# A change to a kernel

A Trainium2 kernel in raw Bass. Each change is traced through the code before it is run; then its result is given, and at the end why.

## The inputs

From the reference program:

~~~python
kernel_name = 'mk_seq_postln_d1_jaxref_r4_0f82a4'
~~~

The reference program's inputs, by name, type and shape:

~~~text
L0_attn_x: float32 [16, 512, 256]
L0_attn_w_q: float32 [256, 256]
L0_attn_w_k: float32 [256, 256]
L0_attn_w_v: float32 [256, 256]
L0_attn_w_o: float32 [256, 256]
L0_ffn_W_base: float32 [256, 256]
L0_ffn_b_base: float32 [256]
L0_ffn_W_enc: float32 [8, 256, 64]
L0_ffn_b_enc: float32 [8, 64]
L0_ffn_W_dec: float32 [8, 64, 256]
L0_ffn_b_dec: float32 [8, 256]
L0_ffn_W_down: float32 [8, 256, 64]
L0_ffn_b_down: float32 [8, 64]
L0_ffn_W_up: float32 [8, 64, 256]
L0_ffn_b_up: float32 [8, 256]
L0_ffn_connected_idx: int32 [8]
~~~

## The kernel

This version passes the check below. Parts that the changes do not touch are left out, as marked.

~~~python
from contextlib import ExitStack
import numpy as np
import concourse.bass as bass
from concourse import mybir
ACT = mybir.ActivationFunctionType
ALU = mybir.AluOpType
AX_X = mybir.AxisListType.X
F32 = mybir.dt.float32
F32R = mybir.dt.float32r
BF16 = mybir.dt.bfloat16
I32 = mybir.dt.int32
P = 128
B, S, E = 16, 512, 256
H, HD = 16, 16
N, HE, R = 8, 64, 64
TT = S // P
EC = E // P
HC = P // HD
SLOTS = 16
GROUP = 4
KPARTS = ("hi", "hi", "mid", "hi", "lo", "mid")
QPARTS = ("hi", "mid", "hi", "lo", "hi", "mid")
PART = {"hi": 0, "mid": 1, "lo": 2}
STACK = len(KPARTS) * HD
MROWS = 2
BLOCKS = N * HE // P
GW = E + 1 + P
EPS = 1e-5
WAYS = 2
LAGS = 5
STACK_INC = 16 * 2 * len(KPARTS)
def nth(b, per, k):
    return b * per + (k + 1)
def build(nc, x, xT, wqT, wkT, wvT, woT, W_base, b_base, encT, b_enc, W_dec, decT, b_dec, b_decT,
          W_down, b_down, W_up, b_up, cidx, cosT, sinT, ident, iota, halves, out):
    with ExitStack() as ctx:
        def sb(name, shape, dt=F32):
            return ctx.enter_context(nc.sbuf_tensor(name, shape, dt))
        def psum(name, shape):
            return ctx.enter_context(nc.psum_tensor(name, shape, F32))
        def sem(name):
            return ctx.enter_context(nc.semaphore(name))
# ... lines 43 to 52 left out
        iot = sb("iot", [1, 2, N])
# ... lines 54 to 58 left out
        cidf = sb("cidf", [1, N])
# ... lines 60 to 84 left out
        lm = sb("lm", [1, 4])
        cand = sb("cand", [1, 4, N])
        idx = sb("idx", [1, 1], I32)
# ... lines 88 to 92 left out
        res2 = sb("res2", [P, TT, E])
# ... lines 94 to 102 left out
        ps_c = psum("ps_c", [P, S])
# ... lines 104 to 111 left out
        xt_in = sem("xt_in")
# ... lines 113 to 128 left out
        stat_mm = sem("stat_mm")
        loss_mm = sem("loss_mm")
        down_mm = sem("down_mm")
        fin_mm = sem("fin_mm")
# ... lines 133 to 137 left out
        stat_rd = sem("stat_rd")
        pick_st = sem("pick_st")
        mid_st = sem("mid_st")
        ylo_st = sem("ylo_st")
# ... lines 142 to 150 left out
        xhi_st = sem("xhi_st")
# ... lines 152 to 156 left out
        xlo_st = sem("xlo_st")
# ... lines 158 to 166 left out
        pr_tmp = pr[:, :, :, :].rearrange("p u j s -> p (u j s)")
        decT_tmp = pr_tmp[:, 0:EC * S].rearrange("p (c n) -> p c n", c=EC)
        wenc_tmp = pr_tmp[:, EC * S:2 * EC * S].rearrange("p (c n) -> p c n", c=EC)
        wo_tmp = pr_tmp[:, 2 * EC * S:2 * EC * S + EC * E].rearrange("p (c n) -> p c n", c=EC)
        wbase_tmp, wq_tmp, wk_tmp = (
            pr_tmp[:, 2 * EC * S + k * EC * E:2 * EC * S + (k + 1) * EC * E].rearrange(
                "p (c n) -> p c n", c=EC) for k in (1, 2, 3))
        wv_tmp = x1[:, 0:EC, 0:E]
        junk = res1[:, :, :].rearrange("p t e -> p (t e)")
        xraw = res2[:, :, :].rearrange("p (c t) e -> p c (t e)", c=EC)
        benc_tmp = midT[0:1, :]
        bdec_row = oT[0:1, :, :].rearrange("p g s -> p (g s)").rearrange("p (n e) -> p n e", n=N)
        bpart_tmp = res1[0:1, 0, :]
        bleft_tmp = res1[0:1, 2:4, :].rearrange("p t e -> p (t e)")
        def exists(b):
            return not isinstance(b, int) or 0 <= b < B
        def tok(t):
            return slice(P * t, P * (t + 1))
        def run(eng, step, setup=()):
            first, last = LAGS, B - 1
            for it in range(first):
                step(it, it % WAYS)
                if it < len(setup):
                    setup[it]()
            with eng.Fori(first, last - WAYS + 1, WAYS) as it:
                nc.disable_value_cache = True
                for w in range(WAYS):
                    eng.get_value_cache().barrier()
                    step(it + w if w else it, (first + w) % WAYS)
            nc.disable_value_cache = False
            for it in range(last, B + LAGS - 1):
                step(it, it % WAYS)
        block = ctx.enter_context(nc.Block())
        @block.sync
        def _(sp):
            n = [0]
            def wait(sem, value):
                sp.wait_ge(sem, value)
                if not isinstance(value, int):
                    sp.sem_inc(sp_passed, 1)
            def const(dst, src):
                sp.dma_start(dst, src).then_inc(const_in, 16)
                n[0] += 1
            def by_chunk(w):
                return w.rearrange("(c p) n -> p c n", p=P)
            def load_x(b):
                sp.dma_start(xraw, by_chunk(xT[b])).then_inc(xt_in, 16)
# ... lines 214 to 222 left out
            const(wenc_tmp, by_chunk(encT))
            const(iot[0:1, :, :], iota)
            const(half[:, :], halves)
            const(bdecT[:, :, :], by_chunk(b_decT))
# ... lines 227 to 233 left out
            const(wup[R + 1:R + 2, :], b_base)
            const(cand[0:1, 3, :].bitcast(I32), cidx)
            assert n[0] == CONSTS, n[0]
            def stack_chunk(b, par, c):
                wait(split, nth(b, 4, 2 * c + 1))
                if exists(b - 2):
                    wait(s_mm, nth(b - 2, 64, 32 * c + 31))
                for t in range(len(KPARTS)):
                    rows = slice(HD * t, HD * (t + 1))
                    heads = slice(HC * c, HC * (c + 1))
                    sp.dma_start(qs[rows, par, heads, :], parts[:, 0, PART[QPARTS[t]], :]
                                 ).then_inc(stack_in[c], 16)
                    sp.dma_start(ks[rows, par, heads, :], parts[:, 1, PART[KPARTS[t]], :]
                                 ).then_inc(stack_in[c], 16)
            def max_rows(b, par, c):
                wait(mt_st, nth(b, 4, 2 * c + 1))
                if exists(b - 2):
                    wait(s_mm, nth(b - 2, 64, 32 * c + 31))
                for k in range(MROWS):
                    sp.dma_start(qs[STACK + k:STACK + k + 1, par, HC * c:HC * (c + 1), :],
                                 mneg[:, k, :]).then_inc(mrow_in[c], 16)
            def store(b, j):
                wait(out_rd, nth(b, 4, 2 * j + 1))
                sp.dma_start(out[b].rearrange("(t p) e -> p t e", p=P)[:, 2 * j:2 * j + 2, :],
                             res2[:, 2 * j:2 * j + 2, :]).then_inc(out_st[j], 16)
            def adapter(b):
                wait(pick_st, nth(b, 7, 6))
                a = sp.value_load(idx[0:1, 0:1], min_val=0, max_val=N - 1)
                if exists(b - 1):
                    wait(fin_mm, nth(b - 1, 2, 1))
# ... lines 264 to 271 left out
            def step(it, par):
                b0, b1, b2, b3, b4 = it, it - 1, it - 2, it - 3, it - 4
                for s in range(SLOTS):
                    if s == 0 and exists(b3):
                        if exists(b3 - 1):
                            wait(x1_st, nth(b3 - 1, 4, 3))
                            wait(stat_rd, nth(b3 - 1, 4, 3))
                        sp.dma_start(res1[:, :, :], x[b3].rearrange("(t p) e -> p t e", p=P)
                                     ).then_inc(xres_in, 16)
                    if s == 1 and exists(b4):
                        adapter(b4)
                    if s == 4 and exists(b2):
                        max_rows(b2, par, 1)
                    if s == 5 and exists(b0):
                        stack_chunk(b0, par, 0)
                    if s == 10 and exists(b1):
                        max_rows(b1, 1 - par, 0)
                    if s in (11, 12) and exists(b4):
                        store(b4, s - 11)
                    if s == 13 and exists(b0) and exists(b0 + 1):
                        if exists(b4):
                            for j in range(2):
                                wait(out_st[j], 16 * (b4 + 1))
                        elif exists(b3):
                            wait(yt_mm, nth(b3, 2, 1))
                        elif it:
                            wait(xlo_st, nth(b0, 2, 1))
                        load_x(b0 + 1)
                    if s == 14 and exists(b0):
                        stack_chunk(b0, par, 1)
            run(sp, step)
            for j in range(2):
                wait(out_st[j], 16 * B)
        @block.gpsimd
        def _(pool):
            nc.gpsimd.memset(vs[:, :, :, :, HD:HD + 1], 1.0).then_inc(setup_pool, 1)
            pool.wait_ge(setup_pool, 1)
            nc.gpsimd.memset(mhalf[:, :], -0.5).then_inc(setup_pool, 1)
            pool.wait_ge(setup_pool, 2)
            nc.gpsimd.memset(wdn2[:, :, :, :].bitcast(F32), 0.0).then_inc(setup_pool, 1)
            pool.wait_ge(setup_pool, 3)
            def split_down(b):
                pool.wait_ge(adapter_in, 64 * (b + 1))
                if exists(b - 1):
                    pool.wait_ge(down_mm, nth(b - 1, 1, 0))
                    pool.wait_ge(wdn_st, nth(b - 1, 2, 1))
                if not isinstance(b, int):
                    pool.sem_inc(pool_passed, 1)
                nc.gpsimd.tensor_copy(wdn2[:, HI, :, 0:R], wdn[:, :, :]).then_inc(wdn_st, 1)
                pool.wait_ge(wdn_st, nth(b, 2, 0))
                nc.gpsimd.tensor_tensor(wdn2[:, LO, :, 0:R], wdn[:, :, :],
                                        wdn2[:, HI, :, 0:R].bitcast(F32),
                                        ALU.subtract).then_inc(wdn_st, 1)
            def inv_std(b, j, var, ve, rstd, done):
                pool.wait_ge(var, nth(b, 8, 4 * j + 3))
                nc.gpsimd.tensor_tensor(rstd[:, 2 * j:2 * j + 2], ve[:, 2 * j:2 * j + 2],
                                        mhalf[:, :], ALU.pow).then_inc(done, 1)
            def normalise(b, j, rready, res, mv, rstd, dst, done):
                pool.wait_ge(rready, nth(b, 2, j))
                if not isinstance(b, int):
                    pool.sem_inc(pool_passed, 1)
                for t in (2 * j, 2 * j + 1):
                    nc.gpsimd.tensor_scalar(dst[:, t, 0:E], res[:, t, :], mv[:, t, 0:1],
                                            rstd[:, t:t + 1], ALU.subtract,
                                            ALU.mult).then_inc(done, 1)
            def low_x(b, par):
                for c in range(EC):
                    pool.wait_ge(xhi_st, nth(b, 2, c))
                    nc.gpsimd.tensor_tensor(xt[:, par, LO, c, :], xraw[:, c, :],
                                            xt[:, par, HI, c, :].bitcast(F32),
                                            ALU.subtract).then_inc(xlo_st, 1)
            def rotate(b, n):
                pool.wait_ge(rope_rd, nth(b, 4, n))
                for k, (src, turn) in enumerate(((rope, cos), (rem, sin))):
                    nc.gpsimd.tensor_tensor(src[:, :], src[:, :], turn[:, :],
                                            ALU.mult).then_inc(rope_mul, 1)
                    pool.wait_ge(rope_mul, nth(b, 8, 2 * n + k))
                nc.gpsimd.tensor_tensor(rope[:, :], rope[:, :], rem[:, :],
                                        ALU.add).then_inc(rope_st, 1)
            def remainder(b, n):
                pool.wait_ge(hi_st, nth(b, 4, n))
                nc.gpsimd.tensor_tensor(rem[:, :], rope[:, :], parts[:, n % 2, 0, :],
                                        ALU.subtract).then_inc(rem_st, 1)
            def low_part(b, n):
                pool.wait_ge(mid_part_st, nth(b, 4, n))
                nc.gpsimd.tensor_tensor(parts[:, n % 2, 2, :], rem[:, :], parts[:, n % 2, 1, :],
                                        ALU.subtract).then_inc(split, 1)
            def step(it, par):
                b0, b3, b4 = it, it - 3, it - 4
                for s in range(SLOTS):
                    if s == 3 and exists(b4):
                        split_down(b4)
                    if s in (6, 7) and exists(b3):
                        j = s - 6
                        inv_std(b3, j, ln1_st, ve1, rstd1, rstd1_st)
                        if exists(b3 - 1):
                            pool.wait_ge(stat_mm, nth(b3 - 1, 4, 3))
                            pool.wait_ge(res2_st, nth(b3 - 1, 2, j))
                        normalise(b3, j, rstd1_st, res1, mv1, rstd1, x1, x1_st)
                    if s in (10, 11) and exists(b4):
                        j = s - 10
                        inv_std(b4, j, ln2_st, ve2, rstd2, rstd2_st)
                        normalise(b4, j, rstd2_st, res2, mv2, rstd2, res2, out_rd)
                    if s - 2 in ROTATE and exists(b0):
                        low_part(b0, ROTATE.index(s - 2))
                    if s - 1 in ROTATE and exists(b0):
                        remainder(b0, ROTATE.index(s - 1))
                    if s in ROTATE and exists(b0):
                        rotate(b0, ROTATE.index(s))
                    if s == SPLIT_X and exists(b0) and exists(b0 + 1):
                        low_x(b0 + 1, 1 - par)
            low_x(0, 0)
            pool.wait_ge(first_in, 16 * 4)
            run(pool, step)
        @block.scalar
        def _(act):
            def copy(dst, src, **kw):
                return nc.scalar.activation(dst, src, ACT.Copy, **kw)
            def exp(b, par, s, j):
                k = 4 * s + j
                act.wait_ge(s_mm, nth(b, 64, k))
                if s >= 2:
                    act.wait_ge(pv_mm, nth(b, 16, s - 2))
                elif exists(b - 1):
                    act.wait_ge(pv_mm, nth(b - 1, 16, 14 + s))
                nc.scalar.activation(pr[:, s % 2, j, :], ps_s[:, k % 2, :], ACT.Exp,
                                     scale=float(HD) ** -0.5).then_inc(exp_st, 1)
            def store_o(b, g):
                act.wait_ge(pv_mm, nth(b, 16, 4 * g + 3))
                if exists(b - 1):
                    act.wait_ge(ot_mm, nth(b - 1, 4, 3))
                copy(oT[:, g, :], ps_o[:, :]).then_inc(o_st, 1)
            def store_v(b, par, j):
                act.wait_ge(v_mm, nth(b, 2, j))
                if exists(b - 2):
                    act.wait_ge(pv_mm, nth(b - 2, 16, 15))
                copy(vs[:, par, 2 * j:2 * j + 2, :, 0:HD],
                     ps_a[:, :].rearrange("p (t h d) -> p t h d", t=2, h=H)).then_inc(v_st, 1)
            def store_yt(b, j):
                act.wait_ge(yt_mm, nth(b, 2, j))
                if exists(b - 1):
                    act.wait_ge(wo_mm, nth(b - 1, 2, 1))
                copy(yT[:, HI, :, 2 * P * j:2 * P * (j + 1)],
                     ps_a[:, :].rearrange("p (c s) -> p c s", c=EC)).then_inc(yt_st, 1)
            def store_x1t(b, j):
                act.wait_ge(x1t_mm, nth(b, 2, j))
                if exists(b - 1):
                    act.wait_ge(fin_mm, nth(b - 1, 2, 1))
                for c in range(EC):
                    copy(x1T[:, HI, c, 2 * P * j:2 * P * (j + 1)], ps_c[:, 2 * P * c:2 * P * (c + 1)],
                         accum_out=xsum[:, c, j:j + 1]).then_inc(x1t_st, 1)
            def store_h(b, t, bank):
                act.wait_ge(enc_mm, nth(b, 4, t))
                if exists(b - 1):
                    act.wait_ge(stat_mm, nth(b - 1, 4, 3))
                nc.scalar.activation(hh[:, t, :], bank[:, :], ACT.Relu).then_inc(h_st, 1)
            def high_x(b, par):
                act.wait_ge(xt_in, 16 * (b + 1))
                if exists(b - 2):
                    act.wait_ge(v_mm, nth(b - 2, 2, 1))
                for c in range(EC):
                    copy(xt[:, par, HI, c, :], xraw[:, c, :]).then_inc(xhi_st, 1)
            def store_qk(b, n):
                act.wait_ge(qk_mm, nth(b, 4, n))
                if n or exists(b - 1):
                    act.wait_ge(split, nth(b, 4, n - 1))
                copy(rope[:, :], ps_a[:, :])
                copy(rem[0:64, :], ps_a[64:P, :])
                copy(rem[64:P, :], ps_a[0:64, :]).then_inc(rope_rd, 1)
            def high_part(b, n):
                act.wait_ge(rope_st, nth(b, 4, n))
                if n >= 2:
                    act.wait_ge(stack_in[0], STACK_INC * (b + 1))
                elif exists(b - 1):
                    act.wait_ge(stack_in[1], STACK_INC * b)
                copy(parts[:, n % 2, 0, :], rope[:, :]).then_inc(hi_st, 1)
            def middle_part(b, n):
                act.wait_ge(rem_st, nth(b, 4, n))
                copy(parts[:, n % 2, 1, :], rem[:, :]).then_inc(mid_part_st, 1)
            def step(it, par):
                b0, b1, b2, b3 = it, it - 1, it - 2, it - 3
                for s in range(SLOTS):
                    if exists(b2):
                        exp(b2, par, s, 0)
                    if exists(b3):
                        if s == 8:
                            store_x1t(b3, 0)
                        if s in (9, 10, 11, 12):
                            store_h(b3, s - 9, ps_c if s == 11 else ps_b)
                    if exists(b2):
                        exp(b2, par, s, 1)
                    if s == 4 and exists(b3):
                        store_yt(b3, 0)
                    if s in (10, 11) and exists(b1):
                        store_v(b1, 1 - par, s - 10)
                    if s in ROTATE and exists(b0):
                        store_qk(b0, ROTATE.index(s))
                    if exists(b2):
                        exp(b2, par, s, 2)
                    if s in (4, 8, 12) and exists(b2):
                        store_o(b2, s // 4 - 1)
                    if exists(b2):
                        exp(b2, par, s, 3)
                    if s == 0 and exists(b3):
                        store_o(b3, 3)
                    if s == 5 and exists(b3):
                        store_yt(b3, 1)
                    if s == 9 and exists(b3):
                        store_x1t(b3, 1)
                    if s - 1 in ROTATE and exists(b0):
                        high_part(b0, ROTATE.index(s - 1))
                    if s - 2 in ROTATE and exists(b0):
                        middle_part(b0, ROTATE.index(s - 2))
                    if s == SPLIT_X and exists(b0) and exists(b0 + 1):
                        high_x(b0 + 1, 1 - par)
            def setup_over():
                act.wait_ge(setup_dve, SETUP_DVE)
                act.wait_ge(setup_pool, 3)
            high_x(0, 0)
            run(act, step, (lambda: None, setup_over))
        @block.vector
        def _(dve):
            n = [0]
            def setup(ins):
                ins.then_inc(setup_dve, 1)
                n[0] += 1
            def seen():
                dve.wait_ge(setup_dve, n[0])
            def split_weight(w, raw):
                setup(nc.vector.tensor_copy(w[:, HI, :, :], raw))
                seen()
                setup(nc.vector.tensor_tensor(w[:, LO, :, :], raw, w[:, HI, :, :].bitcast(F32),
                                              ALU.subtract))
# ... lines 505 to 530 left out
            seen()
            setup(nc.vector.tensor_scalar(wstat[:, :, 0:E], wdec_tmp, -2.0, None, ALU.mult))
            for m in range(BLOCKS):
                setup(nc.vector.tensor_tensor_reduce(junk[:, 0:E], wdec_tmp[:, m, :],
                                                     bdec_tmp[:, m, :], 2.0, 0.0, ALU.mult,
                                                     ALU.add, wstat[:, m, E:E + 1]))
                seen()
            for a in range(N):
                setup(nc.vector.tensor_tensor_reduce(junk[0:1, 0:E], bdec_row[:, a, :],
                                                     bdec_row[:, a, :], float(S), 0.0, ALU.mult,
                                                     ALU.add, bnorm[0:1, a:a + 1]))
                seen()
            setup(nc.vector.tensor_scalar(bdecT[:, :, :], bdecT[:, :, :], -2.0, None, ALU.mult))
            setup(nc.vector.tensor_copy(cidf[:, :], cand[0:1, 3, :].bitcast(I32)))
            dve.wait_ge(setup_pe, 1)
            for k in range(2):
# ... lines 547 to 552 left out
            def maximum(b, par, s, t):
                k = 4 * s + t
                dve.wait_ge(m_mm, nth(b, 64, k))
                if k == 0 and exists(b - 2):
                    dve.wait_ge(mt_mm, nth(b - 2, 2, 1))
                nc.vector.tensor_reduce(mx[:, par, t, s:s + 1], ps_m[:, k % 2, :], AX_X,
                                        ALU.max).then_inc(mx_rd, 1)
            def negate(b, c):
                dve.wait_ge(mt_mm, nth(b, 2, c))
                if c:
                    dve.wait_ge(mrow_in[0], 16 * MROWS * (b + 1))
                elif exists(b - 1):
                    dve.wait_ge(mrow_in[1], 16 * MROWS * b)
                nc.vector.tensor_scalar(mneg[:, 0, :], ps_a[0:HC, :], -1.0, None,
                                        ALU.mult).then_inc(mt_st, 1)
                dve.wait_ge(mt_st, nth(b, 4, 2 * c))
                nc.vector.scalar_tensor_tensor(out=mneg[:, 1, :], in0=ps_a[0:HC, :], scalar=-1.0,
                                               in1=mneg[:, 0, :], op0=ALU.mult,
                                               op1=ALU.subtract).then_inc(mt_st, 1)
            def divide(b, t):
                dve.wait_ge(ot_mm, nth(b, 4, t))
                if t or exists(b - 1):
                    dve.wait_ge(y_st, nth(b, 8, 2 * t - 1))
                v = ps_b[:, :].rearrange("p (h d) -> p h d", h=H)
                nc.vector.reciprocal(rsum[:, :], v[:, :, HD]).then_inc(y_st, 1)
                dve.wait_ge(y_st, nth(b, 8, 2 * t))
                if exists(b + 3):
                    dve.wait_ge(xlo_st, nth(b + 3, 2, 1))
                elif exists(b - 2):
                    dve.wait_ge(out_st[t // 2], 16 * (b - 1))
                nc.vector.tensor_tensor(res2[:, t, :].rearrange("p (h d) -> p h d", h=H),
                                        v[:, :, 0:HD],
                                        rsum[:, :].unsqueeze(2).to_broadcast([P, H, HD]),
                                        ALU.mult).then_inc(y_st, 1)
            def low_y(b, j):
                dve.wait_ge(yt_st, nth(b, 2, j))
                if exists(b - 1):
                    dve.wait_ge(wo_mm, nth(b - 1, 2, 1))
                cols = slice(2 * P * j, 2 * P * (j + 1))
                nc.vector.tensor_tensor(yT[:, LO, :, cols],
                                        ps_a[:, :].rearrange("p (c s) -> p c s", c=EC),
                                        yT[:, HI, :, cols].bitcast(F32),
                                        ALU.subtract).then_inc(ylo_st, 1)
            def low_x1(b, j):
                dve.wait_ge(x1t_st, nth(b, 4, 2 * j + 1))
                if exists(b - 1):
                    dve.wait_ge(fin_mm, nth(b - 1, 2, 1))
                cols = slice(2 * P * j, 2 * P * (j + 1))
                nc.vector.tensor_tensor(x1T[:, LO, :, cols],
                                        ps_c[:, :].rearrange("p (c s) -> p c s", c=EC),
                                        x1T[:, HI, :, cols].bitcast(F32),
                                        ALU.subtract).then_inc(x1lo_st, 1)
            def residual(b, j, ready, done, bank, other, res):
                dve.wait_ge(ready, nth(b, 2, j))
                tiles = slice(2 * j, 2 * j + 2)
                nc.vector.tensor_tensor(res[:, tiles, :], bank[:, :].rearrange("p (t e) -> p t e", t=2),
                                        other[:, tiles, 0:E], ALU.add).then_inc(done, 1)
            def moments(b, j, ready, done, res, bn):
                dve.wait_ge(ready, nth(b, 2, j))
                nc.vector.bn_stats(bn[:, 2 * j, :], res[:, 2 * j, :])
                nc.vector.bn_stats(bn[:, 2 * j + 1, :], res[:, 2 * j + 1, :]).then_inc(done, 1)
            def variance(b, j, done, bn, mv, ve, used):
                if exists(b - 1):
                    dve.wait_ge(used, nth(b - 1, 4, 2 * j + 1))
                dve.wait_ge(done, nth(b, 8, 4 * j))
                if not isinstance(b, int):
                    dve.sem_inc(dve_passed, 1)
                nc.vector.bn_aggr(mv[:, 2 * j, :], bn[:, 2 * j, :]).then_inc(done, 1)
                nc.vector.bn_aggr(mv[:, 2 * j + 1, :], bn[:, 2 * j + 1, :]).then_inc(done, 1)
                dve.wait_ge(done, nth(b, 8, 4 * j + 2))
                tiles = slice(2 * j, 2 * j + 2)
                nc.vector.tensor_scalar(ve[:, tiles], mv[:, tiles, 1], EPS, None,
                                        ALU.add).then_inc(done, 1)
            def add1(b, j):
                dve.wait_ge(xres_in, 16 * (b + 1))
                residual(b, j, wo_mm, res1_st, ps_b, res1, res1)
            def add2(b, j):
                if exists(b + 1):
                    dve.wait_ge(yt_mm, nth(b + 1, 2, j))
                elif exists(b - 1):
                    dve.wait_ge(out_st[j], 16 * b)
                residual(b, j, fin_mm, res2_st, ps_c, x1, res2)
            def weigh(b, m):
                dve.wait_ge(stat_mm, nth(b, 4, m))
                if m == 0 and exists(b - 1):
                    dve.wait_ge(loss_mm, nth(b - 1, 1, 0))
                if m or exists(b - 1):
                    dve.wait_ge(stat_rd, nth(b, 4, m - 1))
                bank = ps_b if m % 2 else ps_c
                nc.vector.tensor_tensor_reduce(junk[:, 0:GW], bank[:, 0:GW], wstat[:, m, :], 1.0, 0.0,
                                               ALU.mult, ALU.add,
                                               acc[:, m:m + 1]).then_inc(stat_rd, 1)
            def pick(b):
                k = [0]
                def link(ins):
                    ins.then_inc(pick_st, 1)
                    k[0] += 1
                    if k[0] < 7:
                        dve.wait_ge(pick_st, nth(b, 7, k[0] - 1))
                dve.wait_ge(loss_mm, nth(b, 1, 0))
                if exists(b - 1):
                    dve.wait_ge(adapter_in, 64 * b)
                loss = ps_c[0:1, 0:N]
                link(nc.vector.tensor_reduce(lm[:, 0:1], loss, AX_X, ALU.min))
                link(nc.vector.tensor_scalar(cand[:, 0, :], loss, lm[:, 0:1], -1000.0, ALU.is_le,
                                             ALU.mult))
                link(nc.vector.tensor_tensor(cand[:, 1, :], cand[:, 0, :], iot[:, 1, :], ALU.add))
                link(nc.vector.tensor_reduce(lm[:, 1:2], cand[:, 1, :], AX_X, ALU.min))
                link(nc.vector.tensor_scalar(cand[:, 2, :], iot[:, 0, :], lm[:, 1:2], None,
                                             ALU.is_equal))
                link(nc.vector.tensor_tensor_reduce(cand[:, 0, :], cand[:, 2, :], cidf[:, :], 1.0,
                                                    0.0, ALU.mult, ALU.add, lm[:, 2:3]))
                link(nc.vector.tensor_copy(idx[:, :], lm[:, 2:3]))
            def middle(b):
                dve.wait_ge(down_mm, nth(b, 1, 0))
                if exists(b - 1):
                    dve.wait_ge(fin_mm, nth(b - 1, 2, 1))
                nc.vector.tensor_scalar(midT[0:R, :], ps_c[0:R, :], bdn[:, 0:1], 0.0, ALU.add,
                                        ALU.max).then_inc(mid_st, 1)
            def step(it, par):
                b1, b2, b3, b4 = it - 1, it - 2, it - 3, it - 4
                for s in range(SLOTS):
                    if exists(b1):
                        maximum(b1, 1 - par, s, 0)
                    if exists(b4):
                        if s == 0:
                            weigh(b4, 3)
                        if s == 1:
                            pick(b4)
                        if s == 4:
                            dve.wait_ge(adapter_in, 64 * (b4 + 1))
                            middle(b4)
                        if s == 7:
                            add2(b4, 1)
                        if s in (10, 11):
                            moments(b4, s - 10, res2_st, ln2_st, res2, bn2)
                    if exists(b3):
                        if s in (2, 3, 5):
                            divide(b3, s - 2)
                        if s == 6:
                            add1(b3, 0)
                        if s >= 13:
                            weigh(b3, s - 13)
                    if exists(b1):
                        maximum(b1, 1 - par, s, 1)
                    if s == 4 and exists(b3):
                        divide(b3, 2)
                    if s == 5 and exists(b4):
                        add2(b4, 0)
                    if s == 6 and exists(b3):
                        moments(b3, 0, res1_st, ln1_st, res1, bn1)
                    if s == 7 and exists(b3):
                        add1(b3, 1)
                    if s in (10, 11) and exists(b4):
                        variance(b4, s - 10, ln2_st, bn2, mv2, ve2, out_rd)
                    if s == 9 and exists(b1):
                        negate(b1, 0)
                    if s == 4 and exists(b3):
                        low_y(b3, 0)
                    if s == 8 and exists(b3):
                        low_x1(b3, 0)
                    if exists(b1):
                        maximum(b1, 1 - par, s, 2)
                    if s == 3 and exists(b2):
                        negate(b2, 1)
                    if s == 6 and exists(b3):
                        variance(b3, 0, ln1_st, bn1, mv1, ve1, x1_st)
                    if s == 7 and exists(b3):
                        moments(b3, 1, res1_st, ln1_st, res1, bn1)
                    if exists(b1):
                        maximum(b1, 1 - par, s, 3)
                    if s == 5 and exists(b3):
                        low_y(b3, 1)
                    if s == 9 and exists(b3):
                        low_x1(b3, 1)
                    if s == 7 and exists(b3):
                        variance(b3, 1, ln1_st, bn1, mv1, ve1, x1_st)
            run(dve, step)
        @block.tensor
        def _(pe):
            def mm(dst, lhsT, rhs, first=True, last=True):
                return nc.tensor.matmul(dst, lhsT, rhs, start=first, stop=last,
                                        skip_group_check=True)
            def decoder_products():
                pe.wait_ge(const_in, 16 * CONSTS)
                pe.wait_ge(setup_dve, SETUP_WV)
                for m in range(BLOCKS):
                    for c in range(EC):
                        ins = mm(ps_b[:, tok(m)], decT_tmp[:, c, tok(m)], decT_tmp[:, c, tok(m)],
                                 c == 0, c == EC - 1)
                ins.then_inc(setup_pe, 1)
            def setup_over():
                pe.wait_ge(setup_dve, SETUP_DVE)
                pe.wait_ge(setup_pool, 3)
            def three(dst, x, w, cols, first, last):
                passes = [(c, i, j) for i, j in ((HI, HI), (HI, LO), (LO, HI)) for c in range(EC)]
                for k, (c, i, j) in enumerate(passes):
                    ins = mm(dst, x[:, i, c, cols], w[:, j, c, :], first and k == 0,
                             last and k == len(passes) - 1)
                return ins
            def scores(b, par, s, j):
                g, c = s // TT, s % TT
                h = GROUP * g + j
                if j == 0 and c == 0 and g % 2 == 0:
                    pe.wait_ge(mrow_in[g // 2], 16 * MROWS * (b + 1))
                k = 4 * s + j
                if k >= 2:
                    pe.wait_ge(exp_st, nth(b, 64, k - 2))
                elif exists(b - 1):
                    pe.wait_ge(exp_st, nth(b - 1, 64, 62 + k))
                rows = slice(0, STACK + MROWS)
                mm(ps_s[:, k % 2, :], ks[rows, par, h, tok(c)], qs[rows, par, h, :]).then_inc(s_mm, 1)
            def max_scores(b, par, s, t):
                if t == 0 and s % HC == 0:
                    pe.wait_ge(stack_in[s // HC], STACK_INC * (b + 1))
                k = 4 * s + t
                if k >= 2:
                    pe.wait_ge(mx_rd, nth(b, 64, k - 2))
                elif exists(b - 1):
                    pe.wait_ge(mx_rd, nth(b - 1, 64, 62 + k))
                rows = slice(0, STACK)
                mm(ps_m[:, k % 2, :], qs[rows, par, s, tok(t)], ks[rows, par, s, :]).then_inc(m_mm, 1)
            def values(b, par, s):
                g, c = s // TT, s % TT
                if c == 0:
                    if g:
                        pe.wait_ge(o_st, nth(b, 4, g - 1))
                    elif exists(b - 1):
                        pe.wait_ge(o_st, nth(b - 1, 4, 3))
                if s == 0:
                    pe.wait_ge(v_st, nth(b, 2, 1))
                pe.wait_ge(exp_st, nth(b, 64, 4 * s + 3))
                for j in range(GROUP):
                    ins = mm(ps_o[32 * j:32 * j + HD + 1, :], vs[:, par, c, GROUP * g + j, :],
                             pr[:, s % 2, j, :], c == 0, c == TT - 1)
                ins.then_inc(pv_mm, 1)
            def project(b, par, n):
                c = n // 2
                if n == 0:
                    pe.wait_ge(xlo_st, nth(b, 2, 1))
                if n == 0:
                    if exists(b - 1):
                        pe.wait_ge(rope_rd, nth(b - 1, 4, 3))
                elif n == 2 and exists(b - 3):
                    pe.wait_ge(ylo_st, nth(b - 3, 2, 1))
                elif n == 2 and exists(b - 2):
                    pe.wait_ge(mt_st, nth(b - 2, 4, 3))
                elif n == 3 and exists(b - 1):
                    pe.wait_ge(v_st, nth(b - 1, 2, 1))
                else:
                    pe.wait_ge(rope_rd, nth(b, 4, n - 1))
                three(ps_a[:, :], wk if n % 2 else wq, xt[:, par, :, :, :], tok(c), True,
                      True).then_inc(qk_mm, 1)
            def project_v(b, par, j):
                if j:
                    pe.wait_ge(v_st, nth(b, 2, 0))
                else:
                    pe.wait_ge(mt_st, nth(b, 4, 1))
                for t in range(2):
                    ins = three(ps_a[:, E * t:E * (t + 1)], xt[:, par, :, :, :], wv,
                                tok(2 * j + t), True, True)
                ins.then_inc(v_mm, 1)
            def turn_maxima(b, par, c):
                pe.wait_ge(mx_rd, nth(b, 64, 32 * c + 31))
                if c and exists(b + 2):
                    pe.wait_ge(rope_rd, nth(b + 2, 4, 1))
                elif c and exists(b + 1):
                    pe.wait_ge(rope_rd, nth(b + 1, 4, 3))
                elif c:
                    pe.wait_ge(v_st, nth(b, 2, 1))
                elif exists(b + 1):
                    pe.wait_ge(rope_rd, nth(b + 1, 4, 2))
                else:
                    pe.wait_ge(ylo_st, nth(b - 2, 2, 1))
                for t in range(TT):
                    ins = nc.tensor.transpose(ps_a[0:HC, tok(t)], mx[:, par, t, HC * c:HC * (c + 1)],
                                              idn[:, :])
                ins.then_inc(mt_mm, 1)
            def turn_o(b, t):
                if t:
                    pe.wait_ge(y_st, nth(b, 8, 2 * t - 1))
                else:
                    pe.wait_ge(o_st, nth(b, 4, 3))
                    if exists(b - 1):
                        pe.wait_ge(stat_rd, nth(b - 1, 4, 3))
                for g in range(H // GROUP):
                    ins = nc.tensor.transpose(ps_b[:, tok(g)], oT[:, g, tok(t)], idn[:, :])
                ins.then_inc(ot_mm, 1)
            def turn_y(b, j):
                pe.wait_ge(y_st, nth(b, 8, 4 * j + 3))
                if j:
                    pe.wait_ge(ylo_st, nth(b, 2, 0))
                elif exists(b + 1):
                    pe.wait_ge(mt_st, nth(b + 1, 4, 3))
                else:
                    pe.wait_ge(ylo_st, nth(b - 1, 2, 1))
                for c in range(EC):
                    for t in range(2):
                        ins = nc.tensor.transpose(ps_a[:, tok(2 * c + t)], res2[:, 2 * j + t, tok(c)],
                                                  idn[:, :])
                ins.then_inc(yt_mm, 1)
            def output(b, j):
                pe.wait_ge(ylo_st, nth(b, 2, j))
                if j:
                    pe.wait_ge(res1_st, nth(b, 2, 0))
                else:
                    pe.wait_ge(y_st, nth(b, 8, 7))
                for t in range(2):
                    ins = three(ps_b[:, E * t:E * (t + 1)], yT, wo, tok(2 * j + t), True, True)
                ins.then_inc(wo_mm, 1)
            def turn_x1(b, j):
                pe.wait_ge(x1_st, nth(b, 4, 2 * j + 1))
                if j:
                    pe.wait_ge(x1lo_st, nth(b, 2, 0))
                elif exists(b - 1):
                    pe.wait_ge(res2_st, nth(b - 1, 2, 1))
                for c in range(EC):
                    for t in range(2):
                        ins = nc.tensor.transpose(ps_c[:, tok(2 * c + t)], x1[:, 2 * j + t, tok(c)],
                                                  idn[:, :])
                ins.then_inc(x1t_mm, 1)
            def encode(b, t, bank):
                pe.wait_ge(x1lo_st, nth(b, 2, t // 2))
                if t == 0:
                    pe.wait_ge(res1_st, nth(b, 2, 1))
                elif t == 1:
                    pe.wait_ge(h_st, nth(b, 4, 0))
                elif t == 2:
                    pe.wait_ge(x1lo_st, nth(b, 2, 1))
                else:
                    pe.wait_ge(h_st, nth(b, 4, 1))
                mm(bank[:, :], ones3[:, :], bias3[:, :], True, False)
                three(bank[:, :], x1T, wenc, tok(t), False, True).then_inc(enc_mm, 1)
            def statistics(b, m):
                bank = ps_b if m % 2 else ps_c
                if m == 0:
                    pe.wait_ge(h_st, nth(b, 4, 3))
                elif m >= 2:
                    pe.wait_ge(stat_rd, nth(b, 4, m - 2))
                for t in range(TT):
                    mm(bank[:, 0:E + 1], hh[:, t, tok(m)], x1[:, t, :], t == 0, t == TT - 1)
            def statistics_h(b, m):
                bank = ps_b if m % 2 else ps_c
                for t in range(TT):
                    ins = mm(bank[:, E + 1:GW], hh[:, t, tok(m)], hh[:, t, tok(m)], t == 0,
                             t == TT - 1)
                ins.then_inc(stat_mm, 1)
            def losses(b):
                pe.wait_ge(stat_rd, nth(b, 4, 3))
                for c in range(EC):
                    for j in range(2):
                        mm(ps_c[0:1, 0:N], xsum[:, c, j:j + 1], bdecT[:, c, :], c == 0 and j == 0,
                           False)
                mm(ps_c[0:1, 0:N], one1[:, :], bnorm[:, :], False, False)
                for m in range(BLOCKS):
                    ins = mm(ps_c[0:1, 2 * m:2 * m + 2], acc[:, m:m + 1], half[:, :], False,
                             m == BLOCKS - 1)
                ins.then_inc(loss_mm, 1)
            def down(b):
                pe.wait_ge(wdn_st, nth(b, 2, 1))
                pe.wait_ge(pick_st, nth(b, 7, 1))
                three(ps_c[:, :], wdn2, x1T, slice(0, P), True, True).then_inc(down_mm, 1)
            def finish(b, j, t):
                if t == 0:
                    if j:
                        pe.wait_ge(res2_st, nth(b, 2, 0))
                    else:
                        pe.wait_ge(mid_st, nth(b, 1, 0))
                dst, rows = ps_c[:, E * t:E * (t + 1)], tok(2 * j + t)
                three(dst, x1T, wbase, rows, True, False)
                ins = mm(dst, midT[:, rows], wup[:, :], False, True)
                if t:
                    ins.then_inc(fin_mm, 1)
            def step(it, par):
                b0, b1, b2, b3, b4 = it, it - 1, it - 2, it - 3, it - 4
                for s in range(SLOTS):
                    def pair(k):
                        if exists(b2):
                            scores(b2, par, s, k)
                        if exists(b1):
                            max_scores(b1, 1 - par, s, k)
                    pair(0)
                    if s in ROTATE and exists(b0):
                        project(b0, par, ROTATE.index(s))
                    if s == 4 and exists(b3):
                        turn_y(b3, 0)
                    if s == 9 and exists(b1):
                        turn_maxima(b1, 1 - par, 0)
                    if s in (10, 11) and exists(b1):
                        project_v(b1, 1 - par, s - 10)
                    pair(1)
                    if s == 0 and exists(b3):
                        values(b3, 1 - par, SLOTS - 1)
                    elif s and exists(b2):
                        values(b2, par, s - 1)
                    pair(2)
                    if exists(b4):
                        if s == 0:
                            losses(b4)
                        if s == 3:
                            down(b4)
                    if s == 3 and exists(b2):
                        turn_maxima(b2, par, 1)
                    if exists(b4):
                        if s == 4:
                            finish(b4, 0, 0)
                    if exists(b3):
                        if s in (1, 2, 3, 4):
                            turn_o(b3, s - 1)
                        if s == 5:
                            turn_y(b3, 1)
                        if s == 6:
                            output(b3, 1)
                        if s == 9:
                            turn_x1(b3, 1)
                        if s in (10, 11):
                            encode(b3, s - 8, ps_c if s == 10 else ps_b)
                        if s >= 12:
                            statistics(b3, s - 12)
# ... lines 972 to 989 left out
HI, LO = 0, 1
CONSTS = 10 + N + 4
SETUP_WV = 4 + 8 + 2
SETUP_QK = 4
SETUP_DVE = 8 + 2 * 6 + 6 + 1 + BLOCKS + N + 2 + 2
SPLIT_X = 14
ROTATE = (0, 3, 8, 12)
def _layouts(inp):
    def c(a):
        return np.ascontiguousarray(a)
    x = np.asarray(inp["L0_attn_x"])
    d = {"x": c(x), "xT": c(x.transpose(0, 2, 1))}
# ... lines 1002 to 1018 left out
    angles = np.power(f(10000.0), f(2.0) * np.arange(HD // 2, dtype=f) / f(HD))
    theta = (angles[:, None] * np.arange(S, dtype=f)[None, :]).astype(np.float64)
    turn = np.repeat(np.cos(theta).astype(f), HC, axis=0)
    d["cosT"] = c(np.concatenate([turn, turn]))
# ... lines 1023 to 1028 left out
def kernel(**inputs):
    import concourse.bacc as bacc
    from concourse.bass_utils import run_bass_kernel_spmd
    nc = bacc.Bacc("TRN2", target_bir_lowering=False, num_devices=1)
    arrays = _layouts(inputs)
    args = {k: nc.dram_tensor(k, a.shape, mybir.dt.from_np(a.dtype), kind="ExternalInput").ap()
            for k, a in arrays.items()}
    out = nc.dram_tensor("out", (B, S, E), F32, kind="ExternalOutput").ap()
    build(nc, **args, out=out)
    r = run_bass_kernel_spmd(nc, [arrays], core_ids=[0])
    return r.results[0]["out"]
~~~

## The check

Each version is built for the chip and then run in the instruction-level simulator with its race detector on. The run must end, and the outputs must be finite and agree with the reference within bounds. A version can fail by a data race, a semaphore race, a deadlock, NaN or inf, wrong values, a read of memory that it has not written, or a refusal by the build. The simulator fills memory that was never written with NaN and refuses most reads of bytes that still belong to an earlier tile.

## Change 1, to the kernel above

~~~diff
--- before.py
+++ after.py
@@ -182,6 +182,8 @@
             return not isinstance(b, int) or 0 <= b < B
         def tok(t):
             return slice(P * t, P * (t + 1))
+        def x_slot(it):
+            return 4 if isinstance(it, int) and it == 0 else SPLIT_X
         def run(eng, step, setup=()):
             first, last = LAGS, B - 1
             for it in range(first):
@@ -288,13 +290,13 @@
                         max_rows(b1, 1 - par, 0)
                     if s in (11, 12) and exists(b4):
                         store(b4, s - 11)
-                    if s == 13 and exists(b0) and exists(b0 + 1):
+                    if s == x_slot(it) - 1 and exists(b0) and exists(b0 + 1):
                         if exists(b4):
                             for j in range(2):
                                 wait(out_st[j], 16 * (b4 + 1))
                         elif exists(b3):
                             wait(yt_mm, nth(b3, 2, 1))
-                        elif it:
+                        else:
                             wait(xlo_st, nth(b0, 2, 1))
                         load_x(b0 + 1)
                     if s == 14 and exists(b0):
@@ -378,7 +380,7 @@
                         remainder(b0, ROTATE.index(s - 1))
                     if s in ROTATE and exists(b0):
                         rotate(b0, ROTATE.index(s))
-                    if s == SPLIT_X and exists(b0) and exists(b0 + 1):
+                    if s == x_slot(it) and exists(b0) and exists(b0 + 1):
                         low_x(b0 + 1, 1 - par)
             low_x(0, 0)
             pool.wait_ge(first_in, 16 * 4)
@@ -460,14 +462,14 @@
                             store_h(b3, s - 9, ps_c if s == 11 else ps_b)
                     if exists(b2):
                         exp(b2, par, s, 1)
-                    if s == 4 and exists(b3):
-                        store_yt(b3, 0)
                     if s in (10, 11) and exists(b1):
                         store_v(b1, 1 - par, s - 10)
                     if s in ROTATE and exists(b0):
                         store_qk(b0, ROTATE.index(s))
                     if exists(b2):
                         exp(b2, par, s, 2)
+                    if s == 4 and exists(b3):
+                        store_yt(b3, 0)
                     if s in (4, 8, 12) and exists(b2):
                         store_o(b2, s // 4 - 1)
                     if exists(b2):
@@ -482,7 +484,7 @@
                         high_part(b0, ROTATE.index(s - 1))
                     if s - 2 in ROTATE and exists(b0):
                         middle_part(b0, ROTATE.index(s - 2))
-                    if s == SPLIT_X and exists(b0) and exists(b0 + 1):
+                    if s == x_slot(it) and exists(b0) and exists(b0 + 1):
                         high_x(b0 + 1, 1 - par)
             def setup_over():
                 act.wait_ge(setup_dve, SETUP_DVE)
@@ -642,27 +644,27 @@
                 nc.vector.tensor_tensor_reduce(junk[:, 0:GW], bank[:, 0:GW], wstat[:, m, :], 1.0, 0.0,
                                                ALU.mult, ALU.add,
                                                acc[:, m:m + 1]).then_inc(stat_rd, 1)
+            def link(b, k, ins):
+                ins.then_inc(pick_st, 1)
+                if k < 6:
+                    dve.wait_ge(pick_st, nth(b, 7, k))
+            def least(b):
+                dve.wait_ge(loss_mm, nth(b, 1, 0))
+                loss = ps_c[0:1, 0:N]
+                link(b, 0, nc.vector.tensor_reduce(lm[:, 0:1], loss, AX_X, ALU.min))
+                link(b, 1, nc.vector.tensor_scalar(cand[:, 0, :], loss, lm[:, 0:1], -1000.0,
+                                                   ALU.is_le, ALU.mult))
+                link(b, 2, nc.vector.tensor_tensor(cand[:, 1, :], cand[:, 0, :], iot[:, 1, :],
+                                                   ALU.add))
+                link(b, 3, nc.vector.tensor_reduce(lm[:, 1:2], cand[:, 1, :], AX_X, ALU.min))
             def pick(b):
-                k = [0]
-                def link(ins):
-                    ins.then_inc(pick_st, 1)
-                    k[0] += 1
-                    if k[0] < 7:
-                        dve.wait_ge(pick_st, nth(b, 7, k[0] - 1))
-                dve.wait_ge(loss_mm, nth(b, 1, 0))
                 if exists(b - 1):
                     dve.wait_ge(adapter_in, 64 * b)
-                loss = ps_c[0:1, 0:N]
-                link(nc.vector.tensor_reduce(lm[:, 0:1], loss, AX_X, ALU.min))
-                link(nc.vector.tensor_scalar(cand[:, 0, :], loss, lm[:, 0:1], -1000.0, ALU.is_le,
-                                             ALU.mult))
-                link(nc.vector.tensor_tensor(cand[:, 1, :], cand[:, 0, :], iot[:, 1, :], ALU.add))
-                link(nc.vector.tensor_reduce(lm[:, 1:2], cand[:, 1, :], AX_X, ALU.min))
-                link(nc.vector.tensor_scalar(cand[:, 2, :], iot[:, 0, :], lm[:, 1:2], None,
-                                             ALU.is_equal))
-                link(nc.vector.tensor_tensor_reduce(cand[:, 0, :], cand[:, 2, :], cidf[:, :], 1.0,
-                                                    0.0, ALU.mult, ALU.add, lm[:, 2:3]))
-                link(nc.vector.tensor_copy(idx[:, :], lm[:, 2:3]))
+                link(b, 4, nc.vector.tensor_scalar(cand[:, 2, :], iot[:, 0, :], lm[:, 1:2], None,
+                                                   ALU.is_equal))
+                link(b, 5, nc.vector.tensor_tensor_reduce(cand[:, 0, :], cand[:, 2, :], cidf[:, :],
+                                                          1.0, 0.0, ALU.mult, ALU.add, lm[:, 2:3]))
+                link(b, 6, nc.vector.tensor_copy(idx[:, :], lm[:, 2:3]))
             def middle(b):
                 dve.wait_ge(down_mm, nth(b, 1, 0))
                 if exists(b - 1):
@@ -678,7 +680,7 @@
                         if s == 0:
                             weigh(b4, 3)
                         if s == 1:
-                            pick(b4)
+                            least(b4)
                         if s == 4:
                             dve.wait_ge(adapter_in, 64 * (b4 + 1))
                             middle(b4)
@@ -695,6 +697,8 @@
                             weigh(b3, s - 13)
                     if exists(b1):
                         maximum(b1, 1 - par, s, 1)
+                    if s == 1 and exists(b4):
+                        pick(b4)
                     if s == 4 and exists(b3):
                         divide(b3, 2)
                     if s == 5 and exists(b4):
@@ -707,8 +711,6 @@
                         variance(b4, s - 10, ln2_st, bn2, mv2, ve2, out_rd)
                     if s == 9 and exists(b1):
                         negate(b1, 0)
-                    if s == 4 and exists(b3):
-                        low_y(b3, 0)
                     if s == 8 and exists(b3):
                         low_x1(b3, 0)
                     if exists(b1):
@@ -721,8 +723,8 @@
                         moments(b3, 1, res1_st, ln1_st, res1, bn1)
                     if exists(b1):
                         maximum(b1, 1 - par, s, 3)
-                    if s == 5 and exists(b3):
-                        low_y(b3, 1)
+                    if s in (4, 5) and exists(b3):
+                        low_y(b3, s - 4)
                     if s == 9 and exists(b3):
                         low_x1(b3, 1)
                     if s == 7 and exists(b3):
@@ -934,8 +936,6 @@
                     pair(0)
                     if s in ROTATE and exists(b0):
                         project(b0, par, ROTATE.index(s))
-                    if s == 4 and exists(b3):
-                        turn_y(b3, 0)
                     if s == 9 and exists(b1):
                         turn_maxima(b1, 1 - par, 0)
                     if s in (10, 11) and exists(b1):
@@ -945,6 +945,8 @@
                         values(b3, 1 - par, SLOTS - 1)
                     elif s and exists(b2):
                         values(b2, par, s - 1)
+                    if s == 4 and exists(b3):
+                        turn_y(b3, 0)
                     pair(2)
                     if exists(b4):
                         if s == 0:
~~~

### Trace

**1. The hunks, in order.**
- `x_slot(it)`: new helper, 4 for the integer 0, else `SPLIT_X` = 14.
- SP `step`: `load_x(b0 + 1)` sits at slot `x_slot(it) - 1`, and `elif it:` becomes `else:`. Touches xraw (res2), `xt_in`, `xlo_st`.
- Pool `step`: `low_x` at `x_slot(it)`. Touches xt LO, xraw, `xlo_st`.
- ACT `step`: `store_yt(b3, 0)` moves from before `exp(..., 2)` to after it. Touches ps_a, yT HI, `yt_st`.
- ACT `step`: `high_x` at `x_slot(it)`. Touches xt HI, `xhi_st`.
- DVE: `pick` is split into `least` (links 0 to 3) and `pick` (links 4 to 6), and the `adapter_in` wait goes to the second. Touches lm, cand, idx, ps_c, `pick_st`.
- DVE `step`: `least` before `maximum(...,1)`, `pick` after it.
- DVE `step`: `low_y(b3, 0)` moves from before `maximum(...,2)` to after `maximum(...,3)`. Touches ps_a, yT LO, `ylo_st`.
- PE `step`: `turn_y(b3, 0)` moves from after `pair(0)` to after `values`. Touches ps_a, res2, `yt_mm`.

**2. SP at it = 0.** `x_slot(0) - 1` = 3. b3 = -3 and b4 = -4 do not exist, so the `else` runs: `wait(xlo_st, nth(b0, 2, 1))` = 2. Does any read of xraw by batch 0 remain open when `load_x(1)` overwrites it? Pool's `low_x(0, 0)` posts the two increments, each after its subtraction of chunk c; each waits `xhi_st` 1 and 2, which ACT posts after its copies from xraw. Both readers are therefore finished. At slot 13 the condition is false for it = 0, so the batch is loaded once. The `else` matters because `it` = 0 is false under the old `elif it`; the earlier slot gets its own wait.

**3. SP later.** it = 1: slot 13, wait `xlo_st` 4, then `load_x(2)`. it = 2: wait 6. it = 3: b3 = 0, wait `yt_mm` 2. it = 4: `out_st`. In the loop `it` is not an int, so `x_slot` gives 14 without a comparison. it = 15: `exists(16)` is false. Only it = 0 differs.

**4. Semaphore `xt_in`.** Could two loads be in flight on it? `load_x(1)` follows `xlo_st` ≥ 2, which follows ACT's `xt_in` ≥ 16, so the first 16 have arrived in full. ACT's next wait is 32. The Trainium skill's DMA page warns that two DMAs in flight on one semaphore can meet a wait early; that does not arise.

**5. ACT and Pool at it = 0, slot 4.** ACT: `high_part(0, 1)` (4 - 1 = 3 is in ROTATE), then `high_x(1, 1)` waits `xt_in` 32. Pool: `remainder(0, 1)` waits `hi_st` 2, then `low_x(1, 1)` waits `xhi_st` 3 and 4. Can they block each other? `high_part` waits `rope_st` 2, from Pool's `rotate` at slot 3. `high_x(1)` waits only on SP's load, which SP issues at slot 3 before `stack_chunk` blocks at slot 5. Pool's `low_part(0, 1)` at slot 5 waits `mid_part_st` 2, and ACT's `middle_part` at slot 5 waits `rem_st` 2, posted before `low_x`. No ring forms.

**6. Does xt[:, 1] hold anything at that time?** `high_x(1)` and `low_x(1)` write half 1; `project(0)` reads half 0. `project(1)` waits `xlo_st` 4. Might a setup temporary lie there? `pr_tmp`, x1, res1, midT and oT are the printed ones. The homes of wdec_tmp and bdec_tmp are left out. In the printed code, ACT waits for `SETUP_DVE` only after it = 1, so the old write in slot 14 of it = 0 was not behind that wait either. The earlier slot removes no wait on setup that the printed ACT code had.

**7. Counts with earlier increments.** `xlo_st` may now be 4 while PE is still in it = 0. All waits are `wait_ge`, and only Pool increments it, in sequence. Closed.

**8. Pick, links.** Old: after link i, for i = 0 to 5, wait `nth(b, 7, i)`. New: `if k < 6: dve.wait_ge(pick_st, nth(b, 7, k))`. Same values; seven increments a batch. For b = 0 they run 1 to 7, for b = 15 they run 106 to 112.

**9. What did the moved `adapter_in` wait guard?** SP reads only idx (`value_load(idx...)`), and idx is written by link 6, still after `adapter_in` ≥ 64·b. Links 0 to 3 write lm[0:2] and cand rows 0 and 1, which no printed line of another engine touches in the loop. DVE also waited `adapter_in` for b - 1 at slot 4 of the previous step, before `middle`. Nothing is exposed.

**10. Values across the interposed maximum.** Link 4 reads lm[:, 1:2] from link 3. The Trainium skill says a Vector read after write on the same engine needs a semaphore or an intervening operation; `least` ends with the wait for link 3. `maximum` writes mx only. PE's `down` waits `pick_st` 7b + 2, when both reads of `loss` in ps_c are done.

**11. Deadlock through `maximum(...,1)` at slot 1.** It waits `m_mm` for k = 5, from PE's `pair(1)`, which needs `mx_rd` of k = 3 and `exp_st` of k = 3 from slot 0. SP is held in `adapter` until link 6, but PE's pair in slot 1 needs nothing SP issues after slot 1. `losses` is in PE slot 0. Closed.

**12. PE's `turn_y(b3, 0)`.** It waits `y_st` for divide 1 and `mt_st` for `negate(b2, 1)`, both DVE slot 3. `pair(1)` and `values(b2, 3)` before it need `mx_rd` and `exp_st` from earlier work, none waiting on `yt_mm`. ps_a sequence stays: project 1, maxima 1, y 0, y 1.

**13. ACT's `store_yt(b3, 0)`.** It now follows `exp(4, 2)`, waiting `s_mm` of k = 18 from `pair(2)`. PE reaches that after `turn_y`, needing `exp_st` of k = 16, already issued by ACT. `store_o(b2, 0)` follows as before. PE's next `values`, in slot 5, waits `o_st`, independent of `ylo_st`.

**14. DVE's `low_y(b3, 0)`.** Slot 4 now runs maxima 0, middle, 1, divide 2, maxima 2 and 3, then `low_y`. Maximum 3 waits on `m_mm` of k = 19. The printed PE instructions between `pair(2)` and the end of the printed part are `finish(b4, 0, 0)`, on `mid_st`, and `turn_o(b3, 3)`, on divide 2; DVE issues both ahead of maximum 2. `pair(3)` itself is in left-out lines. `turn_y(b3, 1)` is the first printed waiter on this `ylo_st`, in slot 5, where divide 3 is also needed. `output(b3, 0)` is called in left-out lines, but it waits for `y_st` of divide 3, later on DVE than the moved `low_y`.

**15. Bank use and overwriting.** The PSUM page says two engines on one bank and quadrant at once collide, reads included. `low_y` waits `yt_st`, so ACT's read of ps_a is over; `turn_y(b3, 1)` waits `ylo_st`. `add2(b4, 0)` overwrites res2 only after `yt_mm`. The yT writes keep their `wo_mm` waits.

**16. Weighing.** No fault was found. The riskiest new access is the early `load_x(1)` into xraw, closed by `wait(xlo_st, nth(b0, 2, 1))` under `else`. The next is `low_y` behind maximum 3, closed by the order of PE's waits. What remains is the left-out placement of setup temporaries and of `pair(3)`. The forecast is a pass.

Verdict before the run: it passes the check (chance of passing: 88 in 100).

### Result

The version passed the check.

## Why change 1 passed

A near version failed with a data race:

~~~text
RaceCondition: Single-core race (core 0)
WRITE(res2) without proper synchronization with prior op READ(res2) which is Pool instruction #9, but this WRITE is only synchronized with Pool instructions through #4. The current op is SDMA packets on HWDGE queue of SP (qSPDynamicHW) engines 0,1,2,3,4,5,6,7,8,9,10,11,12,13,14,15 (#27 on engine 0).
Prior Instruction I-945 :  PL TensorTensor wait:S[xhi_st]>=1 out=[dt.float32r@xt_set+1024:[[4096, 128], [1, 512]]] in=[dt.float32@res2_set:[[1024, 128], [1, 512]], dt.float32@xt_set:[[4096, 128], [1, 512]]] op=AluOpType.subtract  update:S[xlo_st]++1
[cut]
~~~

From that version to this one:

~~~diff
--- before.py
+++ after.py
@@ -297,5 +297,5 @@
                         elif exists(b3):
                             wait(yt_mm, nth(b3, 2, 1))
-                        elif it:
+                        else:
                             wait(xlo_st, nth(b0, 2, 1))
                         load_x(b0 + 1)
~~~

The easiest place to break was the first reload of `xraw`, which is a view of `res2`. Change 1 moves the load for batch 1 from slot 13 to slot 3 of trip 0. There neither b4 nor b3 exists, so only the last branch can hold the DMA back.

Under `else`, SP runs `wait(xlo_st, nth(b0, 2, 1))`, which is 2 for b0 = 0. Pool posts those two increments from its two subtractions in `low_x(0, 0)`, the last readers of `xraw` for batch 0. Each waits for ACT's `xhi_st` copy of the same chunk, so ACT's reads are over too.

The near version kept `elif it:`. With `it` = 0 that is false, so no branch of that test waits before `load_x(1)`. Its message shows that: an SP queue DMA writes `res2` while synchronized with Pool only through #4, and the prior read is Pool #9, I-945, a subtract waiting `xhi_st` >= 1 and updating `xlo_st`. That is the chunk 0 subtraction of `low_x(0, 0)`. The rule comes from the code and the message: when the last reader is a compute instruction on another engine, a DMA needs a wait that covers that reader's completion before it overwrites the buffer.

The other moves keep their waits, except that the `adapter_in` wait now comes after links 0 to 3, which do not write `idx`.

On a chip. No chip run of this version is shown, and a pass in the simulator leaves that open.

The trace in hindsight. The forecast was right. Step 2 decided it: it put `xlo_st` at 2 before `load_x(1)` and named the `else`, the line missing from the near version.





Steps 6 and 14 rest partly on left-out lines: the setup temporaries' homes, and `pair(3)`. The simulator pass settles both doubts for the checker.

To carry over. When a buffer's reload moves earlier in the first trip of a pipelined loop, check that the first trip's branch waits on the last reader's semaphore, since a test such as `elif it:` skips the wait at 0.
